# A change to a kernel

A Trainium2 kernel in raw Bass. Each change is traced through the code before it is run; then its result is given, and at the end why.

## The inputs

From the reference program:

~~~python
kernel_name = 'mk_dlrm_tower_d1_rec_r8_a25f33'
~~~

The reference program's inputs, by name, type and shape:

~~~text
dense_ctx: float32 [512, 16]
ids: int32 [512, 32]
tbl_0: float32 [125000, 64]
tbl_1: float32 [125000, 64]
tbl_2: float32 [125000, 64]
tbl_3: float32 [1250, 64]
tbl_4: float32 [1000, 64]
tbl_5: float32 [12500, 64]
tbl_6: float32 [12500, 64]
tbl_7: float32 [12500, 64]
tbl_8: float32 [1250, 64]
tbl_9: float32 [1250, 64]
tbl_10: float32 [1000, 64]
tbl_11: float32 [1250, 64]
tbl_12: float32 [1250, 64]
tbl_13: float32 [1000, 64]
tbl_14: float32 [1250, 64]
tbl_15: float32 [1250, 64]
tbl_16: float32 [1000, 64]
tbl_17: float32 [1250, 64]
tbl_18: float32 [1250, 64]
tbl_19: float32 [1000, 64]
tbl_20: float32 [1250, 64]
tbl_21: float32 [1250, 64]
tbl_22: float32 [1250, 64]
tbl_23: float32 [1250, 64]
tbl_24: float32 [1250, 64]
tbl_25: float32 [12500, 64]
tbl_26: float32 [1250, 64]
tbl_27: float32 [12500, 64]
tbl_28: float32 [12500, 64]
tbl_29: float32 [1250, 64]
tbl_30: float32 [12500, 64]
tbl_31: float32 [1250, 64]
W_top1: float32 [272, 512]
b_top1: float32 [512]
W_top2: float32 [512, 256]
b_top2: float32 [256]
W_top3: float32 [256, 1]
L0_rec_W0: float32 [128, 1024]
L0_rec_b0: float32 [128]
L0_rec_W1: float32 [128, 4096]
L0_rec_b1: float32 [128]
~~~

## The kernel

This version passes the check below.

~~~python
import concourse.bass as bass
from concourse import mybir
from contextlib import ExitStack
import numpy as np
B = 512
M = 32
D = 64
O = 128
HALF = M // 2
SHIFTS = 4
LAST = 4
QUART = HALF // 2
GRAM = QUART
OUTER, INNER, SQUARE, NEXT = 0, 16, 24, 32
NEAR = QUART * (QUART + 1) // 2
FAR = HALF
PAIRS = NEAR + 2 * FAR
COLS = PAIRS + GRAM + 1
VCOLS = NEAR + 1 + FAR
WIDE_Z = HALF + QUART
NEAR_X, FAR_X = QUART * WIDE_Z, QUART * HALF
UNIT = 32
SUB = UNIT // 2
GROUP = 8
UNITS = 4
CHUNK = UNIT * UNITS
CHUNKS = B // CHUNK
ALL = CHUNKS * UNITS
PER_GATHER = 128 // M
TILES = UNIT // PER_GATHER
NARROW = 2
BLOCKS = [(u, 2) for u in range(0, ALL - 2, 2)] + [(ALL - 2, 1), (ALL - 1, 1)]
TOP1, TOP2 = 512, 256
DENSE = 16
BANK = 512
W1_PARTS = (0, 2, 8, 16, 24, 32)
def build(nc, table, ids, base, w1t, w0p, w0x, w0g, cin_b, top1, top1d, top2, top3, b_top, dense, out):
    F32, I32 = mybir.dt.float32, mybir.dt.int32
    ALU, ACT = mybir.AluOpType, mybir.ActivationFunctionType
    with ExitStack() as ctx:
        def sb(name, cols, dt=F32):
            return ctx.enter_context(nc.sbuf_tensor(name, [128, cols], dt))
        def sem(name):
            return ctx.enter_context(nc.semaphore(name))
        def at(t, col, dims, part=0, parts=128):
            row = t[:, :].ap[0][0]
            return bass.AP(t[:, :].tensor, part * row + col, [[row, parts]] + dims)
        t_sb = sb("t_sb", 2 * COLS * CHUNK)
        coef = sb("coef", M * (NEAR_X + FAR_X))
        coef_t_at = COLS * CHUNK
        rows = sb("rows", UNITS * TILES * D)
        prod = [sb(f"prod{n}", SUB // 2 * 4 * COLS) for n in range(4)]
        xx = [sb(f"xx{n}", SUB * M) for n in range(2)]
        w1_sb = sb("w1_sb", M * O)
        w0g_sb = sb("w0g_sb", GRAM * O)
        ident = sb("ident", 128)
        stack = [sb(f"stack{n}", UNIT * n) for n in (1, 2)]
        acc_sb = [sb(f"acc_sb{n}", 2 * O) for n in range(2)]
        hid1 = [sb(f"hid1_{n}", TOP1) for n in range(2)]
        hid2 = [sb(f"hid2_{n}", TOP2) for n in range(2)]
        y_sb = sb("y_sb", B)
        cin_bias = sb("cin_bias", 4)
        top_bias = sb("top_bias", 6)
        top3_sb = sb("top3_sb", 2)
        idx = sb("idx", ALL * TILES, I32)
        cross = coef
        far_at = M * NEAR_X
        near_in, far_in = 0, 2 * 4 * (NEAR + 1)
        cross_in = far_in + 2 * 2 * 4 * FAR
        base_in = cross_in + 2 * 4 * QUART * WIDE_Z
        ids_in = base_in + idx.shape[1]
        w0p_at = coef_t_at + 128 * VCOLS
        w0x_at = w0p_at + 2 * 4 * VCOLS
        top1_at, top1d_at = 0, 2 * TOP1
        top2_at = top1d_at + TOP1
        dense_at = top2_at + 4 * TOP2
        z_at = dense_at + B
        psum = ctx.enter_context(nc.psum_tensor("psum", [128, 8 * BANK], F32))
        def bank(n, col=0, cols=BANK, part=0, parts=128):
            return psum[part:part + parts, n * BANK + col:n * BANK + col + cols]
        XT = (0, 6)
        ACC = 1
        TG = 2
        TOP = 7
        Z_BANK = [TOP] * 6 + [XT[0]] * 3
        C_BANKS = (TOP, ACC, TG, TG + 1)
        W_BANKS = (TG, TG + 1, TG + 2, TG + 3, ACC, TOP)
        ids_in_sb = sem("ids_in_sb")
        w0p_in_sb, w0x_in_sb = sem("w0p_in_sb"), sem("w0x_in_sb")
        w1_in_sb = [sem(f"w1_in_sb{n}") for n in range(len(W1_PARTS) - 1)]
        small_in_sb = sem("small_in_sb")
        top_in_sb = sem("top_in_sb")
        w0g_in_sb = sem("w0g_in_sb")
        idx_ready = sem("idx_ready")
        ident_zero, ident_ready = sem("ident_zero"), sem("ident_ready")
        gathered = [[sem(f"gathered{s}_{g}") for g in range(2)] for s in range(UNITS)]
        xt_done = sem("xt_done")
        xx_ready = sem("xx_ready")
        gram_ready = sem("gram_ready")
        prod_ready = sem("prod_ready")
        fills_ready = sem("fills_ready")
        w0_ready = sem("w0_ready")
        bias_ready = sem("bias_ready")
        t_done = sem("t_done")
        t_copied = [sem(f"t_copied{p}") for p in range(2)]
        packed = [sem(f"packed{b}") for b in range(len(BLOCKS))]
        block_done = sem("block_done")
        acc_copied = sem("acc_copied")
        z_done, z_copied = sem("z_done"), sem("z_copied")
        stack_ready = sem("stack_ready")
        u_done = sem("u_done")
        u_copied = sem("u_copied")
        fold_step = sem("fold_step")
        coef_tr = sem("coef_tr")
        coef_ready = [sem(f"coef_ready{n}") for n in range(2)]
        l1_done, l1_ready = sem("l1_done"), sem("l1_ready")
        l2_done, l2_ready = sem("l2_done"), sem("l2_ready")
        l3_done, l3_ready = sem("l3_done"), sem("l3_ready")
        stored = sem("stored")
        SLOTS = [(n, 2) for n in range(0, M, 2)]
        STEPS_W = (("near", 0), ("near", 1), ("far", 0), ("far", 1), ("near", 2), ("near", 3))
        for kind, n in STEPS_W:
            SLOTS += [(QUART * n + x, 2) for x in range(0, QUART, 2)] if kind == "near" else [(HALF * n + x, 4) for x in range(0, HALF, 4)]
        FIRST = M // 2
        V_GROUPS = -(-VCOLS // 4)
        COPIER = [n % 2 for n in range(V_GROUPS)]
        FOLD_ALL = 12
        TOP_DMAS = 6
        def wait(eng, s, n):
            if n > 0:
                eng.wait_ge(s, n)
        block = ctx.enter_context(nc.Block())
        def t_at(u):
            return u // UNITS % 2 * COLS * CHUNK + u % UNITS * UNIT
        def copier(group, p):
            return int(p == 1 and (group % 2 == 1 if 8 <= group < 4 * (ALL - 1) else group < 8 or group % 4 > 1))
        def copied(n, groups):
            return sum(copier(i, p) == n if i // 4 >= NARROW else p == n == 0 for i in range(groups) for p in range(2))
        def transpose_rows(pe, u, g):
            pe.wait_ge(gathered[u % UNITS][g], 16 * TILES // 2 * (u // UNITS + 1))
            for ready in (xx_ready, prod_ready):
                wait(pe, ready, 2 * (u - 1) + g + 1)
            for t in range(TILES // 4):
                c = (u % UNITS * TILES + TILES // 2 * g + 2 * t) * D
                last = pe.matmul(bank(XT[g], 128 * t, 128), rows[:, c:c + 2 * D], ident[:, :],
                                 is_transpose=True, start=True, stop=True)
            last.then_inc(xt_done, 1)
        def narrow_group(pe, u, v):
            g = v // 2
            p, x0 = prod[2 * (u % 2) + g], g * SUB // 2 * M
            for n in range(GROUP // 2):
                j = GROUP // 2 * (v % 2) + n
                x = x0 + j * M
                for k in range(2):
                    for e in range(2):
                        y = (4 * j + 2 * k + e) * COLS
                        for r in range(2):
                            last = pe.matmul(bank(TG + 2 * (v % 2) + r, n * COLS, COLS, 32 * (2 * e + k), M),
                                             xx[u % 2][D * r:D * (r + 1), x:x + M],
                                             p[D * r:D * (r + 1), y:y + COLS], start=True, stop=True)
            return last
        def wide_group(pe, u, v):
            g = v // 2
            p, x0 = prod[2 * (u % 2) + g], g * SUB // 2 * M
            for n in range(2):
                for i in range(2):
                    j = 4 * (v % 2) + 2 * i + n
                    x, y = x0 + j * M, 4 * j * COLS
                    for k in range(2):
                        for r in range(2):
                            last = pe.matmul(bank(TG + 2 * (v % 2) + r, 2 * n * COLS, 2 * COLS, 32 * (2 * i + k), M),
                                             xx[u % 2][D * r:D * (r + 1), x:x + M],
                                             p[D * r:D * (r + 1), y + 2 * k * COLS:y + 2 * (k + 1) * COLS],
                                             start=True, stop=True)
            return last
        def t_group(pe, u, v):
            if v % 2 == 0:
                pe.wait_ge(gram_ready, 2 * u + v // 2 + 1)
                pe.wait_ge(prod_ready, 2 * u + v // 2 + 1)
            for n in range(2):
                wait(pe, t_copied[n], copied(n, 4 * u + v - 1))
            last = (narrow_group if u < NARROW else wide_group)(pe, u, v)
            last.then_inc(t_done, 1)
        def t_half(pe, u, g):
            t_group(pe, u, 2 * g)
            t_group(pe, u, 2 * g + 1)
        def copy_t(eng, copy, n, u, v):
            if u == UNITS and v < 2:
                eng.wait_ge(coef_tr, V_GROUPS)
            if u >= 2 * UNITS:
                eng.wait_ge(block_done, (u - 2 * UNITS) // 2 + 1)
            eng.wait_ge(t_done, 4 * u + v + 1)
            if u < NARROW:
                src = at(psum, (TG + 2 * (v % 2)) * BANK, [[1, COLS], [BANK, 2], [COLS, GROUP // 2]])
                dst = at(t_sb, t_at(u) + v * GROUP // 2, [[CHUNK, COLS], [SUB, 2], [1, GROUP // 2]])
                copy(dst, src).then_inc(t_copied[n], 1)
            for p in range(2 if u >= NARROW else 0):
                if copier(4 * u + v, p) != n:
                    continue
                for e in range(2):
                    src = at(psum, (TG + 2 * (v % 2)) * BANK + e * COLS, [[1, COLS], [BANK, 2], [2 * COLS, 2]], D * p, D)
                    dst = at(t_sb, t_at(u) + v * GROUP + 4 * p, [[CHUNK, COLS], [2, 2], [1, 2]], D * e, D)
                    last = copy(dst, src)
                last.then_inc(t_copied[n], 1)
        def act_copy_t(act, u, v):
            copy_t(act, lambda o, i: act.activation(o, i, ACT.Copy), 0, u, v)
        def dve_copy_t(dve, u, v):
            copy_t(dve, dve.tensor_copy, 1, u, v)
        def act_xx(act, u, g):
            act.wait_ge(xt_done, 2 * u + g + 1)
            wait(act, t_done, 4 * (u - 2) + 2 * (g + 1))
            x0 = g * SUB // 2 * M
            act.activation(xx[u % 2][:, x0:x0 + SUB // 2 * M], bank(XT[g], 0, SUB // 2 * M), ACT.Copy).then_inc(xx_ready, 1)
        def act_gram(act, u, g):
            act.wait_ge(xx_ready, 2 * u + g + 1)
            wait(act, t_done, 4 * (u - 2) + 2 * (g + 1))
            src = at(xx[u % 2], g * SUB // 2 * M, [[GRAM, 2 * SUB], [1, GRAM]])
            dst = at(prod[2 * (u % 2) + g], PAIRS, [[COLS, 2 * SUB], [1, GRAM]])
            act.activation(dst, src, ACT.Copy).then_inc(gram_ready, 1)
        def products(dve, u, g):
            p, x, x0 = prod[2 * (u % 2) + g], xx[u % 2], g * SUB // 2 * M
            dve.wait_ge(xt_done, 2 * u + g + 1)
            dve.wait_ge(xx_ready, 2 * u + g + 1)
            wait(dve, t_done, 4 * (u - 2) + 2 * (g + 1))
            def pairs(col, out, first, a, second, b):
                return dve.tensor_tensor(at(p, col, out), at(psum, XT[g] * BANK + a, first), at(x, x0 + b, second), ALU.mult)
            pairs(OUTER, [[COLS, 2 * SUB], [4, 4], [1, 4]], [[QUART, 2 * SUB], [1, 4], [0, 4]], 0,
                  [[QUART, 2 * SUB], [0, 4], [1, 4]], 4)
            pairs(INNER, [[COLS, 2 * SUB], [4, 2], [2, 2], [1, 2]], [[QUART, 2 * SUB], [4, 2], [1, 2], [0, 2]], 0,
                  [[QUART, 2 * SUB], [4, 2], [0, 2], [1, 2]], 2)
            pairs(SQUARE, [[COLS, 2 * SUB], [1, QUART]], [[QUART, 2 * SUB], [1, QUART]], 0,
                  [[QUART, 2 * SUB], [1, QUART]], 0)
            pairs(NEXT, [[COLS, 2 * SUB], [1, 4]], [[QUART, 2 * SUB], [2, 4]], 0, [[QUART, 2 * SUB], [2, 4]], 1)
            pairs(NEAR, [[COLS, 2 * SUB], [1, 2 * FAR]], [[HALF, SUB], [1, QUART], [0, QUART]], 0,
                  [[HALF, SUB], [0, QUART], [1, QUART]], QUART).then_inc(prod_ready, 1)
        Z_HALF, Z_QUART = (QUART, 0, 0, 0), (0, HALF, HALF, HALF)
        def w_bank(n):
            return W_BANKS[n % len(W_BANKS)]
        def w_bank_free(pe, n):
            wait(pe, u_copied, n - len(W_BANKS) + 1)
        def pair_products(pe, n):
            x0, count = SLOTS[n]
            w_bank_free(pe, n)
            if n == 0:
                pe.wait_ge(w0_ready, 1)
            for x in range(x0, x0 + count):
                if x in W1_PARTS:
                    pe.wait_ge(w1_in_sb[W1_PARTS.index(x)], 16)
                last = pe.matmul(bank(w_bank(n), (x - x0) * 4 * VCOLS, 4 * VCOLS), w1_sb[:, x * O:(x + 1) * O],
                                 at(t_sb, w0p_at + x // HALF * 4 * VCOLS, [[1, 4 * VCOLS]]), start=True, stop=True)
            last.then_inc(u_done, 1)
        def near_products(pe, n):
            x0, count = SLOTS[n]
            w_bank_free(pe, n)
            if n == FIRST:
                pe.wait_ge(w0_ready, 2)
            for x in range(x0, x0 + count):
                last = pe.matmul(bank(w_bank(n), (x - x0) * NEAR_X, NEAR_X), w1_sb[:, x * O:(x + 1) * O],
                                 at(t_sb, w0x_at + x // QUART * NEAR_X, [[1, NEAR_X]]), start=True, stop=True)
            last.then_inc(u_done, 1)
        def far_products(pe, n):
            x0, count = SLOTS[n]
            w_bank_free(pe, n)
            q = x0 // QUART ^ 1
            for x in range(x0, x0 + count):
                last = pe.matmul(bank(w_bank(n), (x - x0) * FAR_X, FAR_X), w1_sb[:, x * O:(x + 1) * O],
                                 at(t_sb, w0x_at + q * NEAR_X + Z_HALF[q], [[WIDE_Z, QUART], [1, HALF]]), start=True, stop=True)
            last.then_inc(u_done, 1)
        def copy_pairs(act, n):
            act.wait_ge(u_done, n + 1)
            src = at(psum, w_bank(n) * BANK, [[4 * VCOLS, 2], [VCOLS, 4], [1, VCOLS]])
            dst = at(t_sb, coef_t_at + SLOTS[n][0], [[1, 2], [M, 4], [128, VCOLS]])
            act.activation(dst, src, ACT.Copy).then_inc(u_copied, 1)
        def copy_cross(act, n):
            x0, count = SLOTS[n]
            c, size = (x0 * NEAR_X, 2 * NEAR_X) if count == 2 else (far_at + x0 * FAR_X, 4 * FAR_X)
            act.wait_ge(u_done, n + 1)
            act.activation(cross[:, c:c + size], bank(w_bank(n), 0, size), ACT.Copy).then_inc(u_copied, 1)
        def add_cross(dve, col, block, field, dims, src, src_dims):
            dst = coef_t_at + col * 128 + M * block + field
            return dve.tensor_tensor(at(t_sb, dst, dims), at(t_sb, dst, dims), at(cross, src, src_dims), ALU.add)
        def near_parts(q):
            k, e = divmod(q, 2)
            if q in (0, 3):
                return [(0, QUART if q == 0 else 0, WIDE_Z)]
            return [(Z_HALF[q], HALF * (1 - k), HALF), (Z_QUART[q], HALF * k + QUART * (1 - e), QUART)]
        def fold_near(dve, q, second):
            YS, XS, block, x = WIDE_Z, NEAR_X, 2 * (q % 2) + q // 2, q * QUART
            for z, f, n in near_parts(q):
                def add(col, dims, x_n, y_n, strides):
                    return add_cross(dve, col, block, f, [[128 * d, c] for d, c in dims] + [[1, n]],
                                     (x + x_n) * XS + y_n * YS + z, [[d, c] for d, (_, c) in zip(strides, dims)] + [[1, n]])
                add(OUTER, [(4, 4), (1, 4)], *((4, 0, (YS, XS)) if second else (0, 4, (XS, YS))))
                for m in (0, 4):
                    add(INNER + m, [(2, 2), (1, 2)], *((m + 2, m, (YS, XS)) if second else (m, m + 2, (XS, YS))))
                last = add(NEXT, [(1, 4)], *((1, 0) if second else (0, 1)), (2 * XS + 2 * YS,))
                if not second:
                    last = add(SQUARE, [(1, QUART)], 0, 0, (XS + YS,))
            last.then_inc(fold_step, 1)
        def fold_far(dve, k, second):
            def add(col, blocks, dims, x, a, src_dims):
                block = [[M * (blocks[1] - blocks[0]), len(blocks)]]
                return add_cross(dve, NEAR + 1 + col, blocks[0], HALF * (1 - k), block + dims + [[1, HALF]],
                                 far_at + (HALF * k + x) * FAR_X + a * HALF, src_dims + [[1, HALF]])
            for half in range(1 if k == 0 else 2):
                blocks, step = ((0, 1, 2, 3), 2) if k == 0 else ((1 - half, 3 - half), 4)
                if second:
                    for n in range(2):
                        last = add(n * QUART, blocks, [[128, QUART]], QUART, 2 * half + n, [[step * HALF, len(blocks)], [FAR_X, QUART]])
                else:
                    last = add(0, blocks, [[128, FAR]], 2 * half, 0, [[step * FAR_X, len(blocks)], [HALF, FAR]])
            last.then_inc(fold_step, 1)
        def copied_w(dve, step):
            dve.wait_ge(u_copied, FIRST + 4 * (step + 1))
        def transpose_coef(pe, n):
            if n == 0:
                pe.wait_ge(fold_step, FOLD_ALL)
            if n >= 4:
                pe.wait_ge(coef_ready[COPIER[n - 4]], COPIER[:n - 3].count(COPIER[n - 4]))
            for i in range(4 * n, min(4 * n + 4, VCOLS)):
                c = coef_t_at + i * 128
                last = pe.matmul(bank(C_BANKS[n % 4], (i - 4 * n) * 128, 128), t_sb[:, c:c + 128],
                                 ident[:, :], is_transpose=True, start=True, stop=True)
            last.then_inc(coef_tr, 1)
        def copy_coef(eng, copy, n):
            c = min(4, VCOLS - 4 * n) * O
            eng.wait_ge(coef_tr, n + 1)
            copy(coef[:, 4 * n * O:4 * n * O + c], bank(C_BANKS[n % 4], 0, c)).then_inc(coef_ready[COPIER[n]], 1)
        PARTS = (0, 13, 25, NEAR + 1, VCOLS)
        T_COL = [*range(NEAR), COLS - 1, *range(NEAR, NEAR + FAR)]
        def pack(sp, b):
            u, units = BLOCKS[b]
            for n in range(2):
                wait(sp, t_copied[n], copied(n, 4 * (u + units)))
            for e in range(2):
                for k in range(2):
                    dims = [[CHUNK, FAR], [1, units * UNIT]]
                    c, p = t_at(u) + NEAR * CHUNK, 2 * M * e + HALF * (1 - k)
                    sp.dma_start(at(t_sb, c, dims, p + M * (1 - k), HALF),
                                 at(t_sb, c + FAR * CHUNK, dims, p + M * k, HALF)).then_inc(packed[b], 16)
        def contract(pe, b, part):
            u, units = BLOCKS[b]
            if part == 0:
                for n in range(2):
                    wait(pe, t_copied[n], copied(n, 4 * (u + units)))
                wait(pe, acc_copied, b)
                for i in range(GRAM):
                    contract_tile(pe, b, i, GRAM, 0, PAIRS + i, w0g_sb[:, i * O:(i + 1) * O])
            if part == 3:
                pe.wait_ge(packed[b], 4 * 16)
            for i in range(PARTS[part], PARTS[part + 1]):
                last = contract_tile(pe, b, i, VCOLS, 1, T_COL[i], coef[:, i * O:(i + 1) * O])
            if part == 3:
                last.then_inc(block_done, 1)
        def contract_tile(pe, b, i, n, half, col, w):
            u, units = BLOCKS[b]
            width = units * UNIT
            places = 128 // width
            c, j = t_at(u) + col * CHUNK, i % places * width
            return pe.matmul(bank(ACC, half * O, O, j, width), t_sb[:, c:c + width], w,
                             start=i < places, stop=i >= n - places, tile_position=(0, j))
        def copy_acc(eng, copy, b):
            eng.wait_ge(block_done, b + 1)
            wait(eng, z_done, b - 1)
            copy(acc_sb[b % 2][:, :], bank(ACC, 0, 2 * O)).then_inc(acc_copied, 1)
        def z_out(b, n):
            width = BLOCKS[b][1] * UNIT
            return bank(Z_BANK[b], 2 * O + n * width, width)
        def sum_z(pe, b):
            if b == 0:
                pe.wait_ge(stack_ready, 2)
            pe.wait_ge(acc_copied, b + 1)
            if Z_BANK[b] == TOP:
                wait(pe, l3_ready, b // 2)
            wait(pe, z_copied, b)
            for n in range(2):
                last = pe.matmul(z_out(b, n), acc_sb[b % 2][:, n * O:(n + 1) * O], stack[BLOCKS[b][1] - 1][:, :],
                                 start=True, stop=True)
            last.then_inc(z_done, 1)
        def copy_z(act, b):
            act.wait_ge(z_done, b + 1)
            u, units = BLOCKS[b]
            for n in range(2):
                last = act.activation(at(w1_sb, z_at + n * B + u * UNIT, [[1, units * UNIT]]), z_out(b, n),
                                      ACT.Identity, bias=cin_bias[:, 2 + n:3 + n])
            last.then_inc(z_copied, 1)
        END = CHUNKS - 1
        L1_LAST = [bank(TG + j, 0, CHUNK) for j in range(TOP1 // 128)]
        L2_LAST = [bank(XT[0], 0, CHUNK), bank(ACC, 0, CHUNK)]
        L3_LAST = bank(TG, 0, CHUNK, 0, 1)
        Z_BLOCKS = [sum(u < UNITS * (c + 1) for u, units in BLOCKS) for c in range(CHUNKS)]
        def l1_out(c, j):
            return L1_LAST[j] if c == END else bank(TOP, j * CHUNK, CHUNK)
        def l2_out(c, j):
            return L2_LAST[j] if c == END else bank(TOP, j * CHUNK, CHUNK)
        def l3_out(c):
            return L3_LAST if c == END else bank(TOP, 2 * CHUNK, CHUNK, 0, 1)
        def l1(pe, c):
            if c == 0:
                pe.wait_ge(top_in_sb, TOP_DMAS * 16)
            def dense_part(j):
                pe.matmul(l1_out(c, j), w1_sb[:, top1d_at + 128 * j:top1d_at + 128 * (j + 1)],
                          w1_sb[:, dense_at + c * CHUNK:dense_at + (c + 1) * CHUNK], start=True, stop=False)
            for j in range(TOP1 // 128 if c == END else 0):
                dense_part(j)
            pe.wait_ge(z_copied, Z_BLOCKS[c])
            for j in range(TOP1 // 128):
                if c < END:
                    dense_part(j)
                for n in range(2):
                    w, z = top1_at + n * TOP1 + 128 * j, z_at + n * B + c * CHUNK
                    last = pe.matmul(l1_out(c, j), w1_sb[:, w:w + 128], w1_sb[:, z:z + CHUNK], start=False, stop=(n == 1))
                if c == END or j == TOP1 // 128 - 1:
                    last.then_inc(l1_done, 1)
        def l1_relu(act, c):
            for j in range(TOP1 // 128):
                act.wait_ge(l1_done, c + 1 + (j if c == END else 0))
                act.activation(hid1[c % 2][:, j * CHUNK:(j + 1) * CHUNK], l1_out(c, j), ACT.Relu,
                               bias=top_bias[:, j:j + 1]).then_inc(l1_ready, 1)
        def l2(pe, c):
            for j in range(TOP2 // 128):
                for n in range(TOP1 // 128):
                    if j == 0 and (c == END or n == 0):
                        pe.wait_ge(l1_ready, TOP1 // 128 * c + (n + 1 if c == END else TOP1 // 128))
                    w = top2_at + n * TOP2 + 128 * j
                    last = pe.matmul(l2_out(c, j), w1_sb[:, w:w + 128], hid1[c % 2][:, n * CHUNK:(n + 1) * CHUNK],
                                     start=(n == 0), stop=(n == 3))
                if c == END or j == TOP2 // 128 - 1:
                    last.then_inc(l2_done, 1)
        def l2_relu(act, c):
            for j in range(TOP2 // 128):
                act.wait_ge(l2_done, c + 1 + (j if c == END else 0))
                act.activation(hid2[c % 2][:, j * CHUNK:(j + 1) * CHUNK], l2_out(c, j), ACT.Relu,
                               bias=top_bias[:, 4 + j:5 + j]).then_inc(l2_ready, 1)
        def l3(pe, c):
            for n in range(TOP2 // 128):
                if c == END or n == 0:
                    pe.wait_ge(l2_ready, TOP2 // 128 * c + (n + 1 if c == END else TOP2 // 128))
                last = pe.matmul(l3_out(c), top3_sb[:, n:n + 1], hid2[c % 2][:, n * CHUNK:(n + 1) * CHUNK],
                                 start=(n == 0), stop=(n == 1))
            last.then_inc(l3_done, 1)
        def copy_y(act, c):
            act.wait_ge(l3_done, c + 1)
            act.activation(y_sb[0:1, c * CHUNK:(c + 1) * CHUNK], l3_out(c), ACT.Copy).then_inc(l3_ready, 1)
        EVEN = 12
        def top_step(u, n):
            c = (u - n) // UNITS
            return c if 0 <= c < END - 1 and u == UNITS * c + n else None
        @block.sync
        def _(sp):
            sp.dma_start(at(t_sb, ids_in, [[1, idx.shape[1]]]).bitcast(I32), ids).then_inc(ids_in_sb, 16)
            sp.dma_start(at(t_sb, near_in, [[1, cross_in - near_in]]), w0p).then_inc(w0p_in_sb, 16)
            for n, (x0, x1) in enumerate(zip(W1_PARTS, W1_PARTS[1:])):
                sp.dma_start(w1_sb[:, x0 * O:x1 * O], w1t[:, x0 * O:x1 * O]).then_inc(w1_in_sb[n], 16)
            sp.dma_start(at(t_sb, cross_in, [[1, base_in - cross_in]]), w0x).then_inc(w0x_in_sb, 16)
            sp.dma_start(cin_bias[:, 0:2], cin_b).then_inc(small_in_sb, 16)
            sp.dma_start(top_bias[:, :], b_top).then_inc(small_in_sb, 16)
            sp.dma_start(w0g_sb[:, :], w0g).then_inc(w0g_in_sb, 16)
            sp.wait_ge(u_done, len(SLOTS))
            sp.dma_start(top3_sb[:, :], top3).then_inc(top_in_sb, 16)
            pack(sp, 0)
            sp.wait_ge(t_done, 4 * 3)
            sp.dma_start(w1_sb[:, top1_at:top1_at + TOP1], top1[:, 0:TOP1]).then_inc(top_in_sb, 16)
            sp.wait_ge(t_done, 4 * 4)
            sp.dma_start(w1_sb[:, top1_at + TOP1:top1_at + 2 * TOP1], top1[:, TOP1:2 * TOP1]).then_inc(top_in_sb, 16)
            pack(sp, 1)
            sp.wait_ge(t_done, 4 * 5)
            sp.dma_start(w1_sb[:, top2_at:top2_at + 4 * TOP2], top2).then_inc(top_in_sb, 16)
            sp.wait_ge(t_done, 4 * 6)
            sp.dma_start(w1_sb[:, top1d_at:top1d_at + TOP1], top1d).then_inc(top_in_sb, 16)
            sp.dma_start(w1_sb[:, dense_at:dense_at + B], dense).then_inc(top_in_sb, 16)
            for b in range(2, len(BLOCKS)):
                pack(sp, b)
            sp.wait_ge(l3_ready, CHUNKS)
            sp.dma_start(out, y_sb[0:1, :]).then_inc(stored, 16)
            sp.wait_ge(stored, 16)
        @block.gpsimd
        def _(pool):
            pool.memset(ident[:, :], 0.0).then_inc(ident_zero, 1)
            pool.wait_ge(ident_zero, 1)
            pool.affine_select(out=ident[:, :], in_=ident[:, :], compare_op=ALU.not_equal, fill=1.0, base=0,
                               pattern=[[-1, 128]], channel_multiplier=1).then_inc(ident_ready, 1)
            pool.wait_ge(idx_ready, 1)
            for u in range(ALL):
                s = u % UNITS
                for n in range(TILES):
                    if u >= UNITS and n % (TILES // 2) == 0:
                        pool.wait_ge(xt_done, 2 * (u - UNITS) + n // (TILES // 2) + 1)
                    c = (s * TILES + n) * D
                    g = u * TILES + n
                    pool.indirect_dma_start(rows[:, c:c + D], None, table[:, :],
                                            bass.IndirectOffsetOnAxis(ap=idx[:, g:g + 1], axis=0))\
                        .then_inc(gathered[s][n // (TILES // 2)], 16)
        @block.tensor
        def _(pe):
            pe.wait_ge(ident_ready, 1)
            for n in range(10):
                pe.matmul(bank(TG, 0, 128), ident[:, :], ident[:, :], start=True, stop=True)
            for n in range(FIRST):
                if n == 9:
                    transpose_rows(pe, 0, 0)
                pair_products(pe, n)
            transpose_rows(pe, 0, 1)
            for step, (kind, _) in enumerate(STEPS_W):
                for n in range(FIRST + 4 * step, FIRST + 4 * (step + 1)):
                    (near_products if kind == "near" else far_products)(pe, n)
                    if n in (FIRST + 6, FIRST + 10):
                        transpose_rows(pe, 1, (FIRST + 6, FIRST + 10).index(n))
                    if n == FIRST + 21:
                        transpose_rows(pe, 2, 0)
            pe.wait_ge(u_copied, len(SLOTS))
            pe.wait_ge(fills_ready, 1)
            for u in range(NARROW):
                t_half(pe, u, 0)
                t_half(pe, u, 1)
            transpose_rows(pe, 2, 1)
            for n in range(V_GROUPS):
                if n == C_BANKS.index(TG):
                    pe.wait_ge(t_copied[0], copied(0, 4 * NARROW - 1))
                transpose_coef(pe, n)
            for n in range(2):
                wait(pe, coef_ready[n], COPIER.count(n))
            pe.wait_ge(w0g_in_sb, 16)
            for u in range(2, EVEN):
                b = u // 2 - 1
                for g in range(2):
                    if b == 0:
                        contract(pe, b, 2 * (u % 2) + g)
                    if u < EVEN - 1:
                        transpose_rows(pe, u + 1, g)
                    t_half(pe, u, g)
                    if u == EVEN - 1:
                        transpose_rows(pe, u + 1, g)
                    if b > 0:
                        contract(pe, b, 2 * (u % 2) + g)
                    if g == 0 and top_step(u, 7) is not None:
                        l1(pe, top_step(u, 7))
                    if g == 1 and top_step(u, 7) is not None:
                        l2(pe, top_step(u, 7))
                    if g == 0 and top_step(u, 8) is not None:
                        l3(pe, top_step(u, 8))
                if u % 2 == 0 and b >= 1:
                    sum_z(pe, b - 1)
            t_half(pe, 12, 0)
            l3(pe, 1)
            contract(pe, 5, 0)
            transpose_rows(pe, 13, 0)
            sum_z(pe, 4)
            t_half(pe, 12, 1)
            contract(pe, 5, 1)
            contract(pe, 5, 2)
            transpose_rows(pe, 13, 1)
            t_half(pe, 13, 0)
            contract(pe, 5, 3)
            transpose_rows(pe, 14, 0)
            sum_z(pe, 5)
            t_half(pe, 13, 1)
            l1(pe, 2)
            transpose_rows(pe, 14, 1)
            t_half(pe, 14, 0)
            contract(pe, 6, 0)
            contract(pe, 6, 1)
            transpose_rows(pe, 15, 0)
            t_half(pe, 14, 1)
            contract(pe, 6, 2)
            transpose_rows(pe, 15, 1)
            contract(pe, 6, 3)
            t_half(pe, 15, 0)
            for part in range(4):
                contract(pe, 7, part)
            t_half(pe, 15, 1)
            sum_z(pe, 6)
            l2(pe, 2)
            contract(pe, 8, 0)
            contract(pe, 8, 1)
            sum_z(pe, 7)
            contract(pe, 8, 2)
            l3(pe, 2)
            contract(pe, 8, 3)
            sum_z(pe, 8)
            l1(pe, 3)
            l2(pe, 3)
            l3(pe, 3)
        @block.scalar
        def _(act):
            def plain(o, i):
                return act.activation(o, i, ACT.Copy)
            act.dma_start(at(t_sb, base_in, [[1, idx.shape[1]]]).bitcast(I32), base).then_inc(ids_in_sb, 16)
            for n in range(FIRST):
                if n == 9:
                    act_xx(act, 0, 0)
                    act_gram(act, 0, 0)
                copy_pairs(act, n)
            act_xx(act, 0, 1)
            act_gram(act, 0, 1)
            for n in range(FIRST, len(SLOTS)):
                if n in (FIRST + 7, FIRST + 11):
                    act_xx(act, 1, (FIRST + 7, FIRST + 11).index(n))
                    act_gram(act, 1, (FIRST + 7, FIRST + 11).index(n))
                copy_cross(act, n)
            def copies(u, g):
                act_copy_t(act, u, 2 * g)
                act_copy_t(act, u, 2 * g + 1)
            def fields_in(u, g):
                act_xx(act, u, g)
                act_gram(act, u, g)
            for u in range(NARROW):
                copies(u, 0)
                copies(u, 1)
                fields_in(2, u)
            for n in range(V_GROUPS):
                if COPIER[n] == 0:
                    copy_coef(act, plain, n)
            act.wait_ge(bias_ready, 1)
            for u in range(2, EVEN):
                if u % 2 == 0 and u >= 4:
                    copy_acc(act, plain, u // 2 - 2)
                for g in range(2):
                    if u < EVEN - 1:
                        fields_in(u + 1, g)
                        copies(u, g)
                    else:
                        copies(u, g)
                        fields_in(u + 1, g)
                    if g == 0 and top_step(u, 7) is not None:
                        l1_relu(act, top_step(u, 7))
                    if g == 1 and top_step(u, 7) is not None:
                        l2_relu(act, top_step(u, 7))
                    if g == 0 and top_step(u, 8) is not None:
                        copy_y(act, top_step(u, 8))
                if u % 2 == 0 and u >= 4:
                    copy_z(act, u // 2 - 2)
            copy_acc(act, plain, 4)
            copies(12, 0)
            copy_y(act, 1)
            fields_in(13, 0)
            copy_z(act, 4)
            copies(12, 1)
            fields_in(13, 1)
            copies(13, 0)
            copy_acc(act, plain, 5)
            fields_in(14, 0)
            copy_z(act, 5)
            copies(13, 1)
            fields_in(14, 1)
            l1_relu(act, 2)
            copies(14, 0)
            fields_in(15, 0)
            copies(14, 1)
            fields_in(15, 1)
            copy_acc(act, plain, 6)
            copies(15, 0)
            copies(15, 1)
            copy_z(act, 6)
            l2_relu(act, 2)
            copy_z(act, 7)
            copy_y(act, 2)
            copy_z(act, 8)
            l1_relu(act, 3)
            l2_relu(act, 3)
            copy_y(act, 3)
        @block.vector
        def _(dve):
            dve.wait_ge(ids_in_sb, 32)
            n = idx.shape[1]
            dve.tensor_tensor(idx[:, :], at(t_sb, ids_in, [[1, n]]).bitcast(I32),
                              at(t_sb, base_in, [[1, n]]).bitcast(I32), ALU.add).then_inc(idx_ready, 1)
            dve.wait_ge(w0p_in_sb, 16)
            for n, c, w, by in ((NEAR + 1, 0, near_in, 0), (FAR, NEAR + 1, far_in, 4 * FAR)):
                size = 4 * n * (2 if by else 1)
                last = dve.tensor_tensor(at(t_sb, w0p_at + c, [[4 * VCOLS, 2], [VCOLS, 4], [1, n]]),
                                         at(t_sb, w, [[by, 2], [n, 4], [1, n]]),
                                         at(t_sb, w + size, [[by, 2], [n, 4], [1, n]]), ALU.add)
            last.then_inc(w0_ready, 1)
            for n in range(8):
                last = dve.memset(at(prod[n // 2], COLS * (1 + SUB * (n % 2)) - 1, [[COLS, SUB]]), 1.0)
            last.then_inc(fills_ready, 1)
            dve.wait_ge(fills_ready, 1)
            products(dve, 0, 0)
            dve.wait_ge(w0x_in_sb, 16)
            n = 4 * QUART * WIDE_Z
            dve.tensor_tensor(at(t_sb, w0x_at, [[1, n]]), at(t_sb, cross_in, [[1, n]]),
                              at(t_sb, cross_in + n, [[1, n]]), ALU.add).then_inc(w0_ready, 1)
            products(dve, 0, 1)
            dve.wait_ge(ident_ready, 1)
            dve.tensor_tensor(stack[1][:, :], ident[:, 0:2 * UNIT], ident[:, 2 * UNIT:4 * UNIT], ALU.add)\
                .then_inc(stack_ready, 1)
            dve.wait_ge(stack_ready, 1)
            dve.tensor_tensor(stack[0][:, :], stack[1][:, 0:UNIT], stack[1][:, UNIT:2 * UNIT], ALU.add)\
                .then_inc(stack_ready, 1)
            dve.wait_ge(small_in_sb, 32)
            dve.tensor_scalar(cin_bias[:, 2:4], cin_bias[:, 0:2], float(D), None, ALU.mult).then_inc(bias_ready, 1)
            copied_w(dve, 0)
            fold_near(dve, 0, False)
            dve.wait_ge(fold_step, 1)
            fold_near(dve, 0, True)
            copied_w(dve, 1)
            fold_near(dve, 1, False)
            dve.wait_ge(fold_step, 3)
            fold_near(dve, 1, True)
            products(dve, 1, 0)
            products(dve, 1, 1)
            copied_w(dve, 2)
            fold_far(dve, 0, False)
            dve.wait_ge(fold_step, 5)
            fold_far(dve, 0, True)
            copied_w(dve, 3)
            fold_far(dve, 1, False)
            dve.wait_ge(fold_step, 7)
            fold_far(dve, 1, True)
            copied_w(dve, 4)
            fold_near(dve, 2, False)
            dve.wait_ge(fold_step, 9)
            fold_near(dve, 2, True)
            copied_w(dve, 5)
            fold_near(dve, 3, False)
            dve.wait_ge(fold_step, 11)
            fold_near(dve, 3, True)
            for n in range(V_GROUPS):
                if COPIER[n] == 1:
                    copy_coef(dve, dve.tensor_copy, n)
            products(dve, 2, 0)
            products(dve, 2, 1)
            for g in range(2):
                products(dve, 3, g)
                dve_copy_t(dve, 2, 2 * g + 1)
            for u in range(3, ALL - 1):
                for g in range(2):
                    dve_copy_t(dve, u, 2 * g + 1)
                    products(dve, u + 1, g)
            copy_acc(dve, dve.tensor_copy, 7)
            dve_copy_t(dve, ALL - 1, 2)
            dve_copy_t(dve, ALL - 1, 3)
            copy_acc(dve, dve.tensor_copy, 8)
def _near():
    out = np.zeros((2, 2, NEAR, 2), np.int64)
    for e in range(2):
        for k in range(2):
            at = [(a, 4 + b) for a in range(4) for b in range(4)]
            at += [(4 * n + a, 4 * n + 2 + b) for n in range(2) for a in range(2) for b in range(2)]
            at += [(h, h) for h in range(QUART)] + [(2 * h, 2 * h + 1) for h in range(4)]
            out[e, k] = np.array(at) + HALF * k + QUART * e
    return out.reshape(4, NEAR, 2)
def _far():
    out = np.zeros((2, 2, 2, FAR, 2), np.int64)
    for x_half in range(2):
        k = 1 - x_half
        for e in range(2):
            for half in range(2):
                a = QUART // 2 * e + 2 * half
                out[x_half, e, k ^ half] = [(HALF * k + a + m // QUART, HALF * k + QUART + m % QUART) for m in range(FAR)]
    return out.reshape(2, 4, FAR, 2)
def _cross():
    out = np.zeros((4, QUART, WIDE_Z, 2), np.int64)
    for q in range(4):
        other = [HALF * (1 - q // 2) + n for n in range(HALF)]
        near = [(q ^ 1) * QUART + n for n in range(QUART)]
        for y in range(QUART):
            out[q, y] = [(q * QUART + y, z) for z in (near + other if q == 0 else other + near)]
    return out
def kernel(**inputs):
    import concourse.bacc as bacc
    from concourse import mybir as _mybir
    from concourse.bass_utils import run_bass_kernel_spmd
    a = {name: np.asarray(x) for name, x in inputs.items()}
    tables = [a[f"tbl_{f}"] for f in range(M)]
    starts = np.cumsum([0] + [t.shape[0] for t in tables])[:-1].astype(np.int32)
    ids = np.concatenate([
        a["ids"][:NARROW * UNIT].reshape(NARROW, 2, TILES // 2, PER_GATHER, M).transpose(3, 4, 0, 2, 1).reshape(128, -1),
        a["ids"][NARROW * UNIT:].reshape(-1, TILES // 2, 2, 2, 2, M).transpose(2, 4, 5, 0, 1, 3).reshape(128, -1)], axis=1)
    base = np.ascontiguousarray(np.broadcast_to(np.tile(starts, PER_GATHER)[:, None], ids.shape))
    w0 = a["L0_rec_W0"].reshape(O, M, M)
    w1 = a["L0_rec_W1"].reshape(O, M, O)
    def both(at):
        return np.stack([w0[:, at[..., 0], at[..., 1]], w0[:, at[..., 1], at[..., 0]]], axis=1)
    near = _near()
    w0n = np.zeros((O, 2, 4, NEAR + 1), w0.dtype)
    w0n[..., :NEAR] = both(near)
    w0n[:, 1, :, :NEAR][:, near[..., 0] == near[..., 1]] = 0
    w0n[:, 0, 0, NEAR] = a["L0_rec_b0"]
    w0p = np.concatenate([w0n.reshape(O, -1), both(_far()).reshape(O, -1)], axis=1)
    w0x = both(_cross())
    w0g = w0.reshape(O, M, 2, 2, GRAM).transpose(3, 2, 1, 4, 0).reshape(128, GRAM * O)
    arrays = {
        "table": np.concatenate(tables, axis=0),
        "ids": ids,
        "base": base,
        "w1t": w1.transpose(2, 1, 0).reshape(O, M * O),
        "w0p": w0p,
        "w0x": w0x.reshape(O, -1),
        "w0g": w0g,
        "cin_b": np.stack([a["L0_rec_b0"], a["L0_rec_b1"]], axis=1),
        "top1": a["W_top1"][:2 * O].reshape(2, O, TOP1).transpose(1, 0, 2).reshape(O, -1),
        "top1d": np.pad(a["W_top1"][2 * O:], ((0, 128 - DENSE), (0, 0))),
        "top2": a["W_top2"].reshape(4, 128, TOP2).transpose(1, 0, 2).reshape(128, -1),
        "top3": a["W_top3"].reshape(2, 128).T,
        "b_top": np.concatenate([a["b_top1"].reshape(4, 128), a["b_top2"].reshape(2, 128)], axis=0).T,
        "dense": np.pad(a["dense_ctx"].T, ((0, 128 - DENSE), (0, 0))),
    }
    arrays = {name: np.ascontiguousarray(x) for name, x in arrays.items()}
    nc = bacc.Bacc("TRN2", target_bir_lowering=False, num_devices=1)
    args = [nc.dram_tensor(name, x.shape, _mybir.dt.from_np(x.dtype), kind="ExternalInput").ap()
            for name, x in arrays.items()]
    out = nc.dram_tensor("out", (4, B // 4), _mybir.dt.float32, kind="ExternalOutput").ap()
    build(nc, *args, out)
    r = run_bass_kernel_spmd(nc, [arrays], core_ids=[0])
    return r.results[0]["out"].reshape(B, 1)
~~~

## The check

Each version is built for the chip and then run in the instruction-level simulator with its race detector on. The run must end, and the outputs must be finite and agree with the reference within bounds. A version can fail by a data race, a semaphore race, a deadlock, NaN or inf, wrong values, a read of memory that it has not written, or a refusal by the build. The simulator fills memory that was never written with NaN and refuses most reads of bytes that still belong to an earlier tile. The race detector takes semaphore waits and drains, with what follows from them, as order. Queue order serves between TensorE's matmuls and transposes, except in the row-tile case below; on another engine it does not order a compute instruction's write after an earlier compute instruction's read, whatever the distance. It also counts as data races, when nothing orders them, two engines on one PSUM bank and 32-partition quadrant, reads included; two matmuls from different row tiles of one tiling mode into one bank and quadrant; and two Pool instructions in which different Q7 cores both read or both write the same 16 partitions, the cores being counted from each operand's start partition. A wait on an engine's compute instruction covers its earlier compute instructions. Most reads of SBUF or PSUM bytes last written under another tensor's name are refused, padding included.

## Change 1, to the kernel above

~~~diff
--- before.py
+++ after.py
@@ -132,10 +132,19 @@
         block = ctx.enter_context(nc.Block())
         def t_at(u):
             return u // UNITS % 2 * COLS * CHUNK + u % UNITS * UNIT
-        def copier(group, p):
-            return int(p == 1 and (group % 2 == 1 if 8 <= group < 4 * (ALL - 1) else group < 8 or group % 4 > 1))
+        BOTH, FIRST_GROUP, SECOND_GROUP = (0, 2), (0, 1), (1, 1)
+        LAST_HALF = 2 * ALL - 1
+        def copier(half, n):
+            if half < 2 * NARROW or half == LAST_HALF - 1:
+                return [(0, BOTH), (1, BOTH)] if n == 0 else []
+            if half == LAST_HALF:
+                return [(n, BOTH)]
+            if half % 4 in (0, 3):
+                return [(0, BOTH), (1, BOTH)] if n == 0 else []
+            return [(1, FIRST_GROUP), (0, BOTH)] if n == 0 else [(1, SECOND_GROUP)]
         def copied(n, groups):
-            return sum(copier(i, p) == n if i // 4 >= NARROW else p == n == 0 for i in range(groups) for p in range(2))
+            halves = sum(copier(h, n) != [] for h in range(2 * NARROW, groups // 2))
+            return (min(groups, 4 * NARROW) if n == 0 else 0) + halves
         def transpose_rows(pe, u, g):
             pe.wait_ge(gathered[u % UNITS][g], 16 * TILES // 2 * (u // UNITS + 1))
             for ready in (xx_ready, prod_ready):
@@ -177,35 +186,41 @@
             if v % 2 == 0:
                 pe.wait_ge(gram_ready, 2 * u + v // 2 + 1)
                 pe.wait_ge(prod_ready, 2 * u + v // 2 + 1)
-            for n in range(2):
-                wait(pe, t_copied[n], copied(n, 4 * u + v - 1))
+            for n in range(2 if u < NARROW or v % 2 == 0 else 0):
+                wait(pe, t_copied[n], copied(n, 4 * u + v - (1 if u < NARROW else 0)))
             last = (narrow_group if u < NARROW else wide_group)(pe, u, v)
             last.then_inc(t_done, 1)
         def t_half(pe, u, g):
             t_group(pe, u, 2 * g)
             t_group(pe, u, 2 * g + 1)
-        def copy_t(eng, copy, n, u, v):
-            if u == UNITS and v < 2:
+        def narrow_copy(act, u, v):
+            act.wait_ge(t_done, 4 * u + v + 1)
+            src = at(psum, (TG + 2 * (v % 2)) * BANK, [[1, COLS], [BANK, 2], [COLS, GROUP // 2]])
+            dst = at(t_sb, t_at(u) + v * GROUP // 2, [[CHUNK, COLS], [SUB, 2], [1, GROUP // 2]])
+            act.activation(dst, src, ACT.Copy).then_inc(t_copied[0], 1)
+        def wide_copy(eng, copy, n, u, g):
+            mine = copier(2 * u + g, n)
+            if not mine:
+                return
+            if u == UNITS and g == 0:
                 eng.wait_ge(coef_tr, V_GROUPS)
             if u >= 2 * UNITS:
                 eng.wait_ge(block_done, (u - 2 * UNITS) // 2 + 1)
-            eng.wait_ge(t_done, 4 * u + v + 1)
+            for p, (t, groups) in mine:
+                eng.wait_ge(t_done, 4 * u + 2 * g + t + groups)
+                for e in range(2):
+                    src = at(psum, (TG + 2 * t) * BANK + e * COLS, [[1, COLS], [BANK, 2 * groups], [2 * COLS, 2]], D * p, D)
+                    dst = at(t_sb, t_at(u) + g * SUB + GROUP * p + 4 * t, [[CHUNK, COLS], [2, 2 * groups], [1, 2]], D * e, D)
+                    last = copy(dst, src)
+            last.then_inc(t_copied[n], 1)
+        def act_copy_t(act, u, g):
             if u < NARROW:
-                src = at(psum, (TG + 2 * (v % 2)) * BANK, [[1, COLS], [BANK, 2], [COLS, GROUP // 2]])
-                dst = at(t_sb, t_at(u) + v * GROUP // 2, [[CHUNK, COLS], [SUB, 2], [1, GROUP // 2]])
-                copy(dst, src).then_inc(t_copied[n], 1)
-            for p in range(2 if u >= NARROW else 0):
-                if copier(4 * u + v, p) != n:
-                    continue
-                for e in range(2):
-                    src = at(psum, (TG + 2 * (v % 2)) * BANK + e * COLS, [[1, COLS], [BANK, 2], [2 * COLS, 2]], D * p, D)
-                    dst = at(t_sb, t_at(u) + v * GROUP + 4 * p, [[CHUNK, COLS], [2, 2], [1, 2]], D * e, D)
-                    last = copy(dst, src)
-                last.then_inc(t_copied[n], 1)
-        def act_copy_t(act, u, v):
-            copy_t(act, lambda o, i: act.activation(o, i, ACT.Copy), 0, u, v)
-        def dve_copy_t(dve, u, v):
-            copy_t(dve, dve.tensor_copy, 1, u, v)
+                narrow_copy(act, u, 2 * g)
+                narrow_copy(act, u, 2 * g + 1)
+            else:
+                wide_copy(act, lambda o, i: act.activation(o, i, ACT.Copy), 0, u, g)
+        def dve_copy_t(dve, u, g):
+            wide_copy(dve, dve.tensor_copy, 1, u, g)
         def act_xx(act, u, g):
             act.wait_ge(xt_done, 2 * u + g + 1)
             wait(act, t_done, 4 * (u - 2) + 2 * (g + 1))
@@ -599,8 +614,7 @@
                     act_gram(act, 1, (FIRST + 7, FIRST + 11).index(n))
                 copy_cross(act, n)
             def copies(u, g):
-                act_copy_t(act, u, 2 * g)
-                act_copy_t(act, u, 2 * g + 1)
+                act_copy_t(act, u, g)
             def fields_in(u, g):
                 act_xx(act, u, g)
                 act_gram(act, u, g)
@@ -723,14 +737,14 @@
             products(dve, 2, 1)
             for g in range(2):
                 products(dve, 3, g)
-                dve_copy_t(dve, 2, 2 * g + 1)
+                dve_copy_t(dve, 2, g)
             for u in range(3, ALL - 1):
                 for g in range(2):
-                    dve_copy_t(dve, u, 2 * g + 1)
+                    dve_copy_t(dve, u, g)
                     products(dve, u + 1, g)
             copy_acc(dve, dve.tensor_copy, 7)
-            dve_copy_t(dve, ALL - 1, 2)
-            dve_copy_t(dve, ALL - 1, 3)
+            dve_copy_t(dve, ALL - 1, 0)
+            dve_copy_t(dve, ALL - 1, 1)
             copy_acc(dve, dve.tensor_copy, 8)
 def _near():
     out = np.zeros((2, 2, NEAR, 2), np.int64)
@@ -767,7 +781,7 @@
     starts = np.cumsum([0] + [t.shape[0] for t in tables])[:-1].astype(np.int32)
     ids = np.concatenate([
         a["ids"][:NARROW * UNIT].reshape(NARROW, 2, TILES // 2, PER_GATHER, M).transpose(3, 4, 0, 2, 1).reshape(128, -1),
-        a["ids"][NARROW * UNIT:].reshape(-1, TILES // 2, 2, 2, 2, M).transpose(2, 4, 5, 0, 1, 3).reshape(128, -1)], axis=1)
+        a["ids"][NARROW * UNIT:].reshape(-1, 2, 2, 2, 2, 2, M).transpose(2, 5, 6, 0, 1, 3, 4).reshape(128, -1)], axis=1)
     base = np.ascontiguousarray(np.broadcast_to(np.tile(starts, PER_GATHER)[:, None], ids.shape))
     w0 = a["L0_rec_W0"].reshape(O, M, M)
     w1 = a["L0_rec_W1"].reshape(O, M, O)
~~~

### Trace

1. The diff, hunk by hunk.
   - `copier` now takes a half (two groups) and an engine, and returns a list of (p, (t, groups)). `copied` counts halves from half 4, plus up to 8 narrow increments on `t_copied[0]`.
   - `t_group`: wide units wait on `t_copied` only at even v, for `4 * u + v` groups. Narrow units keep `4u+v-1`.
   - `copy_t` becomes `narrow_copy` (ACT) and `wide_copy` (ACT or DVE). These read PSUM banks 2..5, write `t_sb`, and increment once per half.
   - ACT and DVE call sites pass g instead of a group. DVE's are `(2, g)`, `(u, g)`, and `(15, 0)`, `(15, 1)`.
   - Host `ids`: the wide part is reshaped to six sample dims with a new transpose.

2. Constants: QUART 8, NEAR 36, FAR 16, PAIRS 68, COLS 77, VCOLS 53, CHUNK 128, ALL 16, LAST_HALF 31. Blocks 0..6 cover two units each; 7 is unit 14 and 8 is unit 15.

3. Does each half get copied exactly once?
   - Halves 4, 7, 8, 11, ... and 30: ACT takes p=0 and p=1, both groups.
   - Halves 5, 6, 9, 10, ..., 29: ACT takes p=1 group 0 and p=0 both groups; DVE takes p=1 group 1.
   - Half 31: `[(n, BOTH)]`, so ACT has p=0 and DVE p=1.
   Every (p, t) pair appears once.

4. Operand patterns. The source is `[[1, 77], [512, 2*groups], [154, 2]]` on 64 partitions from 64p, starting at bank 2+2t. With BOTH it walks banks 2,3,4,5, ending inside bank 5. That is three free dims, fp32, in the same form as before with a longer bank count. The advanced notes of the Trainium skill say trn2 may read several PSUM banks in one instruction. The destination is `g*16 + 8p + 4t + 2*bank + n`, at most 15+16 = 31, so it stays in its unit. `e` selects partitions 64e and source offset 77e, matching the `2 * COLS` output width of `wide_group`. The operands are legal and in bounds.

5. Is the sample order still right? In `wide_group`, `j = 4*(v%2)+2i+n`. The pair of tiles is t, i picks partitions 64i (so p = i), n picks the column pair, and r picks the bank and the tile parity. The position written is 16g+8p+4t+2r+n. The new reshape names bits (16, 8, 4, 2, 1), axes 1..5. The transpose `(2, 5, 6, 0, 1, 3, 4)` puts bits 8, 1 and the feature on partitions, and unit, 16, 4, 2 on columns. Partition is therefore 64p+32n+feature and tile is 4g+2t+r. `transpose_rows` takes tiles 4g+2t and 4g+2t+1, giving x columns `128t+64p+32n` and partition half r. All five bits agree, and dense and output order are untouched. `base` repeats by feature alone, so it still fits.

6. Counts. `copied(0, 7)` before `transpose_coef` into TG is min(7, 8) = 7, groups 0..6; group 6 was the last in banks 2,3, so that reuse is guarded. Narrow `copied(0, -1)` is -1 and is skipped. `copied(0, 8)` = 8 and `copied(1, 8)` = 0. For block 1, `copied(n, 16)`: ACT 8+4 = 12, DVE halves 5 and 6 = 2. Each nonempty `wide_copy` increments once, so the totals match. At the end ACT reaches 8+28 = 36; DVE has halves 5, 6, ..., 25, 26 (12), 29 and 31, so 14.

7. Can a wide odd group overwrite unread PSUM, having no wait? At u=2, v=0 PE waits t_copied[0] >= 8, then writes banks 2,3; v=1 writes banks 4,5, whose last readers were also in those 8. At u=4, v=2 it waits for halves up to 8. At u=15, v=2 it waits for halves up to 30. The even wait covers all four banks, and the C_BANKS use is closed by the `coef_ready` waits before u=2.

8. Bank conflicts between readers. In half 5, ACT's first read (banks 2,3, partitions 64..127) starts at t_done 4u+2g+1, while PE may be writing banks 4,5: different banks. ACT's p=0 read waits for +2 and covers quadrants 0,1. DVE waits `t + groups` = 2 and reads banks 4,5 on quadrants 2,3. In half 31 the two engines are split by quadrant. The PSUM page of the Trainium skill says different quadrants of one bank run clean. No conflict remains.

9. The lost `coef_tr` wait. DVE returns early at half 8 because `mine` is empty, so it does not execute `wide_copy`'s `eng.wait_ge(coef_tr, V_GROUPS)`. Its first write to the second buffer, where the coefficients lay, is half 9. Is that ordered? It waits t_done >= 16+2+2 = 20. PE issued all coefficient transposes before `t_half(2, 0)`, and a wait on an engine's compute instruction covers its earlier compute instructions. PE itself waited for `fold_step` and `u_copied`, so DVE's folds and ACT's `copy_pairs` are behind it too. The t_done wait closes this.

10. Reuse of `t_sb` from u=8: both engines wait block_done (u-8)//2+1 in each nonempty call. Block (u-8)//2 waited for both `t_copied` counts and for `packed`, so earlier writes, pack DMAs and matmul reads all precede. DVE's skipped calls write nothing. The byte ranges of ACT (g16+0..7, +8..11) and DVE (+12..15) in halves 17, 18, ..., 29 are disjoint, as are ACT's (+0..7) and DVE's (+8..15) in half 31.

11. Deadlock in the loop. PE at u: T(u+1,0), t(u,0), T(u+1,1), t(u,1). t(u,1) needs copies(u,0); ACT reaches it after fields_in(u+1,0), which needs T(u+1,0) and the earlier t(u-1,0). DVE does copy(u,0), then products(u+1,0) (at u=2 the other way round), both fed already. t(u+1,0) needs copies(u,1), which stands before ACT's next `copy_acc`. At u=11 the order is swapped on both sides consistently.

12. Deadlock in the tail.
   - t(12,1) needs half 24, and ACT copies it before `copy_y(1)`.
   - t(13,0) needs half 25: ACT copies it after `copy_z(4)`, and `sum_z(4)` is earlier on PE; DVE copies it after products(13,0).
   - t(13,1) needs half 26, copied before copy_acc(5).
   - t(14,0) needs half 27, after copy_z(5), whose `sum_z(5)` was issued.
   - t(14,1) needs half 28, after l1_relu(2), whose l1 was issued.
   - t(15,0) needs half 29: ACT follows fields_in(15,0), with T(15,0) issued; DVE follows products(15,0).
   - t(15,1) needs half 30, ACT only, after copy_acc(6), fed by contract(6,3).
   - contract(8,0) needs half 31: DVE gets there after copy_acc(7), whose block_done 8 and z_done 6 exist.
   Every needed producer stands earlier.

13. Final banks. `l1(pe, 3)` reuses banks 2..5 only after contract(8,0) waited for half 31 on both engines. `sum_z(6)` uses bank 0 after prod_ready 32. Neither ordering is lost.

14. Weighing: no fault was found. The riskiest access is DVE's half-9 write over the old coefficient area without `wide_copy`'s `coef_tr` wait; `eng.wait_ge(t_done, 4 * u + 2 * g + t + groups)` closes it through PE order. The version is expected to pass.

Verdict before the run: it passes the check (chance of passing: 92 in 100).

### Result

The version passed the check.

## Why change 1 passed

A near version failed with a data race:

~~~text
PsumBankConflict: PSUM bank conflict (core 0): Activation READ(psum) and the earlier DVE READ(psum) both use PSUM bank 2, partitions 64-95, and nothing orders them: the earlier instruction is DVE instruction #121 and engine Activation is only synchronized with DVE instructions through #110.
Prior Instruction I-3622 : DVE TensorCopy wait:S[t_done]>=10 out=[dt.float32@t_sb_set+1261640:[[19712, 64], [128, 77], [1, 8]]] in=[dt.float32@psum_set+263245:[[4096, 64], [1, 77], [512, 4], [154, 2]]]  update:S[t_copied1]++1
[cut]
~~~

From that version to this one:

~~~diff
--- before.py
+++ after.py
@@ -133,10 +133,17 @@
         def t_at(u):
             return u // UNITS % 2 * COLS * CHUNK + u % UNITS * UNIT
+        BOTH, FIRST_GROUP, SECOND_GROUP = (0, 2), (0, 1), (1, 1)
         LAST_HALF = 2 * ALL - 1
-        def copier(half, c):
-            return int(half >= 2 * NARROW and c >= (2 if half == LAST_HALF else 4 if half == LAST_HALF - 1 else 3))
+        def copier(half, n):
+            if half < 2 * NARROW or half == LAST_HALF - 1:
+                return [(0, BOTH), (1, BOTH)] if n == 0 else []
+            if half == LAST_HALF:
+                return [(n, BOTH)]
+            if half % 4 in (0, 3):
+                return [(0, BOTH), (1, BOTH)] if n == 0 else []
+            return [(1, FIRST_GROUP), (0, BOTH)] if n == 0 else [(1, SECOND_GROUP)]
         def copied(n, groups):
-            halves = [n in [copier(h, c) for c in range(4)] for h in range(2 * NARROW, groups // 2)]
-            return (min(groups, 4 * NARROW) if n == 0 else 0) + sum(halves)
+            halves = sum(copier(h, n) != [] for h in range(2 * NARROW, groups // 2))
+            return (min(groups, 4 * NARROW) if n == 0 else 0) + halves
         def transpose_rows(pe, u, g):
             pe.wait_ge(gathered[u % UNITS][g], 16 * TILES // 2 * (u // UNITS + 1))
@@ -193,5 +200,5 @@
             act.activation(dst, src, ACT.Copy).then_inc(t_copied[0], 1)
         def wide_copy(eng, copy, n, u, g):
-            mine = [c for c in range(4) if copier(2 * u + g, c) == n]
+            mine = copier(2 * u + g, n)
             if not mine:
                 return
@@ -200,10 +207,10 @@
             if u >= 2 * UNITS:
                 eng.wait_ge(block_done, (u - 2 * UNITS) // 2 + 1)
-            eng.wait_ge(t_done, 4 * u + 2 * (g + 1))
-            for c in mine:
-                p, e = divmod(c, 2)
-                src = at(psum, TG * BANK + e * COLS, [[1, COLS], [BANK, 4], [2 * COLS, 2]], D * p, D)
-                dst = at(t_sb, t_at(u) + g * SUB + GROUP * p, [[CHUNK, COLS], [2, 4], [1, 2]], D * e, D)
-                last = copy(dst, src)
+            for p, (t, groups) in mine:
+                eng.wait_ge(t_done, 4 * u + 2 * g + t + groups)
+                for e in range(2):
+                    src = at(psum, (TG + 2 * t) * BANK + e * COLS, [[1, COLS], [BANK, 2 * groups], [2 * COLS, 2]], D * p, D)
+                    dst = at(t_sb, t_at(u) + g * SUB + GROUP * p + 4 * t, [[CHUNK, COLS], [2, 2 * groups], [1, 2]], D * e, D)
+                    last = copy(dst, src)
             last.then_inc(t_copied[n], 1)
         def act_copy_t(act, u, g):
~~~

The easiest place to break is partitions 64 to 127 of banks 2 to 5, since both engines read them for halves such as 5. `return [(1, FIRST_GROUP), (0, BOTH)] if n == 0 else [(1, SECOND_GROUP)]` keeps them apart: there ACT reads banks 2 and 3 and DVE reads banks 4 and 5, and ACT's other reads are on partitions 0 to 63. In half 31, `[(n, BOTH)]` splits the engines by quadrant instead. Across halves, PE's even-group waits on both `t_copied` semaphores put the earlier reads before the next `t_done`.

The near version split by column half. With `c >= 3` DVE took p=1, e=1 and ACT took p=1, e=0, both over `[BANK, 4]` from `TG * BANK`. The message shows DVE at `t_done>=10`, which is u=2, g=0, reading from bank 2 over 64 partitions, with an unordered Activation read on bank 2, partitions 64-95. ACT's copy of p=1, e=0 in the same half is the likely partner. Different columns do not help: the check counts a bank and 32-partition quadrant, reads included. The Trainium skill's PSUM page agrees, reporting the collision error for a ScalarE read with a VectorE read even at disjoint columns. Here half 4 belongs wholly to ACT.

On a chip. No chip run of this version is shown, and a pass in the simulator leaves that open.

The trace in hindsight. The forecast was right. Step 8 decided it, with step 3's list of who copies what: it separates the readers by bank in half 5, which the near version did not do, and by quadrant in half 31, which the near version did already. One slip is in step 1: it says that both new functions increment once per half, but `narrow_copy` increments once per group. Step 6 counts those increments correctly, so the verdict does not rest on the slip. Recounted: 36 and 14 final increments, 12 and 2 for block 1, DVE's half-9 wait at 20. The pass also bears out, for the simulator, the sample order of step 5, the dropped `coef_tr` wait of step 9 and the tail order of step 12. Step 14 ranked the half-9 write as riskiest, while the near run shows the shared quadrants of step 8 were the place that broke.

To carry over. When PSUM evacuation is divided between ScalarE and VectorE, list each engine's bank and 32-partition quadrant for every copy that can overlap. Disjoint columns in one bank and quadrant do not separate two engines, even when both only read.
